# A change to a kernel

A Trainium2 kernel in raw Bass. Each change is traced through the code before it is run; then its result is given, and at the end why.

## The inputs

From the reference program:

~~~python
kernel_name = 'mk_gnn_preln_d2_gnn_r32_0f3869'
~~~

The reference program's inputs, by name, type and shape:

~~~text
x: float32 [3125, 64]
src: int32 [53125]
dst: int32 [53125]
edge_attr_16: float32 [53125, 16]
L0_gnn_W0: float32 [64, 64]
L0_gnn_b0: float32 [64]
L0_gnn_W1: float32 [64, 64]
L0_gnn_b1: float32 [64]
L0_gnn_W2: float32 [64, 64]
L0_gnn_b2: float32 [64]
L1_gnn_W_att1: float32 [144, 144]
L1_gnn_b_att1: float32 [144]
L1_gnn_W_att2: float32 [1, 144]
L1_gnn_b_att2: float32 [1]
L1_gnn_W_lin: float32 [64, 64]
L1_gnn_b_lin: float32 [64]
L1_gnn_W_ih: float32 [192, 64]
L1_gnn_b_ih: float32 [192]
L1_gnn_W_hh: float32 [192, 64]
L1_gnn_b_hh: float32 [192]
~~~

## The kernel

This version passes the check below. Parts that the changes do not touch are left out, as marked.

~~~python
import concourse.bass as bass
from concourse import mybir
from contextlib import ExitStack
F32 = mybir.dt.float32
BF16 = mybir.dt.bfloat16
F16 = mybir.dt.float16
I32 = mybir.dt.int32
ALU = mybir.AluOpType
ACT = mybir.ActivationFunctionType
AX = mybir.AxisListType
P = 128
N, D, ED, E = 3125, 64, 16, 53125
H1 = 2 * D + ED
# ... lines 14 to 18 left out
T = -(-E // P)
LAST_P = E // T
LAST_E = E - LAST_P * T
PAIR = 2 * P
NG = (E + NB * (PAIR - 1)) // PAIR
NG += NG % 4 and 4 - NG % 4
TT = 2 * NG
A_PART = (0, 0, 0, 1, 1, 1, 2, 2)
W_PART = (0, 1, 2, 0, 1, 2, 0, 1)
REC = 2 + len(A_PART) * ED // 2
TRASH = P * TT
WIN = 512
AC = NB * P
ACOLS = NB * AC + WIN
HW = H1 + 1
QL = HW + D
BIG = 2.0 ** 100
EPS = 1e-5
SPLIT3 = (0, 1, 2)
class Chain:
    def __init__(self, eng, sem, base=0):
        self.eng, self.sem, self.base, self.n = eng, sem, base, 0
    def link(self, ins):
        self.n += 1
        ins.then_inc(self.sem, 1)
        self.eng.wait_ge(self.sem, self.base + self.n)
    def step(self, idx, per):
# ... lines 46 to 53 stand in the diff
        step(i, i % unroll, lambda l, i=i: 0 <= i - l < count)
    if loops:
        with eng.Fori(0, loops) as r:
            for u in range(unroll):
                step(r * unroll + (head + u), u, lambda l: True)
    for i in range(head + loops * unroll, count + lag):
        step(i, i % unroll, lambda l, i=i: 0 <= i - l < count)
def node_parts():
    return (0, BN - BN % 16), (BN - BN % 16, BN)
def known(i):
    return isinstance(i, int)
def gnn_kernel(nc, x, src, dst, attr, w_gcn, b_gcn, w_att1t, b_att1, w_att2, b_att2, w_lint, b_lin,
               w_iht, b_ih, w_hht, b_hh, eye, upper, part_mask, out, dbg=None):
    dbg = dbg or {}
    table = nc.dram_tensor("edge_records", [TRASH + P, REC], F32, kind="Internal").ap()
    qtable = nc.dram_tensor("target_rows", [NB * P, QL], F32, kind="Internal").ap()
    with ExitStack() as ctx:
        def sb(name, shape, dt=F32):
            return ctx.enter_context(nc.sbuf_tensor(name, shape, dt))
        keep = dict(
            ident=sb("ident", [P, P]), identb=sb("identb", [P, P], BF16),
            upper=sb("upper_tri", [P, P]), ones=sb("ones", [P, P]), onesb=sb("onesb", [P, 1], BF16),
            iota=sb("iota_cols", [P, WIN], F16),
            x=sb("x_nodes", [P, NB, D]), h=sb("h_nodes", [P, NB, D]),
            bin_row=sb("bin_row", [1, NG + 8]),
            dinv=sb("dinv", [P, NB + 1]),
            wg=sb("w_gcn_sb", [D, 3, D]), bg=sb("b_gcn_sb", [P, 3, D]),
# ... lines 81 to 89 left out
def layernorm_relu(nc, v, ch, xin, hout, tmp, sq, st, eps_std_wait, sqrt_ready):
    ch.link(nc.vector.tensor_reduce(st[:, 0, :], xin, AX.X, ALU.add))
    ch.link(nc.vector.tensor_scalar(st[:, 0, :], st[:, 0, :], 1.0 / D, None, ALU.mult))
    ch.link(nc.vector.tensor_tensor(tmp, xin, st[:, 0, :].unsqueeze(2).to_broadcast([P, NB, D]), ALU.subtract))
    ch.link(nc.vector.tensor_tensor(sq, tmp, tmp, ALU.mult))
    ch.link(nc.vector.tensor_reduce(st[:, 1, :], sq, AX.X, ALU.add))
    nc.vector.tensor_scalar(st[:, 1, :], st[:, 1, :], 1.0 / D, EPS, ALU.mult, ALU.add).then_inc(sqrt_ready, 1)
    v.wait_ge(eps_std_wait, 1)
    ch.link(nc.vector.reciprocal(st[:, 3, :], st[:, 2, :]))
    ch.link(nc.vector.tensor_tensor(sq, tmp, st[:, 3, :].unsqueeze(2).to_broadcast([P, NB, D]), ALU.mult))
    ch.link(nc.vector.tensor_scalar(hout, sq, 0.0, None, ALU.max))
def rank_and_scatter(nc, ctx, keep, x, src, dst, attr, w_gcn, b_gcn, eye, upper, table, dbg):
    def sb(name, shape, dt=F32):
        return ctx.enter_context(nc.sbuf_tensor(name, shape, dt))
    def sem(name):
        return ctx.enter_context(nc.semaphore(name))
    UN = 16
    HALF = UN // 2
# ... lines 108 to 113 left out
    ring = sb("record_ring", [P, 2, HALF, REC])
    ring_i = sb("row_ring", [P, 2, HALF], I32)
    gate = sb("gate", [1, 2])
    with ExitStack() as c1:
# ... lines 118 to 128 left out
        hot = sb1("bin_hot", [P, NB, T])
# ... lines 130 to 138 left out
        pad = sb1("pad_records", [P, TT // 8, REC])
# ... lines 140 to 158 left out
        def edge_parts(dst_tile, dram, per):
# ... lines 160 to 164 left out
            rest = rest.unsqueeze(0)
            return [(dst_tile[0:main], full[0:main]), (dst_tile[main:LAST_P], full[main:LAST_P]),
                    (dst_tile[LAST_P:P, 0:LAST_E], rest)]
        with nc.Block() as block:
# ... lines 169 to 183 left out
            def _(act):
                act.dma_start(keep["ident"][:], eye).then_inc(loaded_const, 16)
# ... lines 186 to 193 left out
                nc.scalar.activation(keep["identb"][:], keep["ident"][:], ACT.Copy).then_inc(copied, 1)
# ... lines 195 to 198 left out
            def _(pool):
# ... lines 200 to 203 left out
                nc.gpsimd.iota(iota_b[:], [[1, NB]], base=0, channel_multiplier=0, allow_small_or_imprecise_dtypes=True)
                nc.gpsimd.iota(eidx[:], [[1, T]], base=0, channel_multiplier=T, allow_small_or_imprecise_dtypes=True)
                nc.gpsimd.iota(iota_g[:], [[1, NG]], base=0, channel_multiplier=0, allow_small_or_imprecise_dtypes=True)
                nc.gpsimd.iota(keep["iota"][:], [[1, WIN]], base=0, channel_multiplier=0,
# ... lines 208 to 218 left out
            def _(v):
# ... lines 220 to 226 left out
                nc.vector.tensor_scalar(int_a[:], src_i[:], float(DIV), None, ALU.mult)
                ch.link(nc.vector.tensor_scalar(int_b[:], dst_i[:], float(DIV), None, ALU.mult))
# ... lines 229 to 231 left out
                nc.vector.scalar_tensor_tensor(lo_f[:], f_a[:], float(-BN), src_i[:], ALU.mult, ALU.add)
                nc.vector.tensor_copy(dst_bin[:], int_b[:])
                nc.vector.scalar_tensor_tensor(dst_lo[:], int_b[:], float(-BN), dst_i[:], ALU.mult, ALU.add)
                nc.vector.scalar_tensor_tensor(dst_f[:], int_b[:], float(P - BN), dst_i[:], ALU.mult, ALU.add)
                v.wait_ge(pool_made, 1)
                ch.link(nc.vector.tensor_tensor(hot[:], f_a[:].unsqueeze(1).to_broadcast([P, NB, T]),
                                                iota_b[:].unsqueeze(2).to_broadcast([P, NB, T]), ALU.is_equal))
                hot2, cum2 = (a[:].rearrange("p b t -> p (b t)") for a in (hot, cum))
                ch.link(nc.vector.tensor_tensor_scan(cum2, hot2, hot2, 0.0, ALU.add, ALU.max))
                ch.link(nc.vector.tensor_copy(ends[:, 1:NB + 1], cum[:, :, T - 1]))
                nc.vector.tensor_tensor(cnt[:], ends[:, 1:NB + 1], ends[:, 0:NB], ALU.subtract).then_inc(counted, 1)
                v.wait_ge(prefixed, 1)
                ch.link(nc.vector.tensor_scalar(tot_i[:], ps_total[:], float(PAIR - 1), None, ALU.add))
                ch.link(nc.vector.tensor_scalar(tot_i[:], tot_i[:], 8, None, ALU.logical_shift_right))
                ch.link(nc.vector.tensor_copy(pairs[:], tot_i[:]))
                ch.link(nc.vector.tensor_tensor_scan(endp[:], pairs[:], pairs[:], 0.0, ALU.add, ALU.max))
                ch.link(nc.vector.tensor_tensor(off[:], endp[:], pairs[:], ALU.subtract))
                ch.link(nc.vector.tensor_scalar(off[:], off[:], float(PAIR), -1.0, ALU.mult, ALU.add))
                ch.link(nc.vector.tensor_tensor(off[:], off[:], ends[:, 0:NB], ALU.subtract))
                ch.link(nc.vector.tensor_tensor(off[:], off[:], ps_before[:], ALU.add))
                ch.link(nc.vector.tensor_tensor(cum[:], cum[:], off[:].unsqueeze(2).to_broadcast([P, NB, T]), ALU.add))
                ch.link(nc.vector.tensor_tensor(cum[:], cum[:], hot[:], ALU.mult))
                ch.link(nc.vector.tensor_reduce(f_a[:], cum[:].rearrange("p b t -> p t b"), AX.X, ALU.add))
# ... lines 255 to 259 left out
                ch.link(nc.vector.scalar_tensor_tensor(f_a[:], f_a[:], float(TT), f_b[:], ALU.mult, ALU.add))
                ch.link(nc.vector.tensor_scalar(f_b[:], eidx[:], float(E), None, ALU.is_ge))
                ch.link(nc.vector.scalar_tensor_tensor(f_b[:], eidx[:], float(TRASH - E), f_b[:], ALU.add, ALU.mult))
                ch.link(nc.vector.tensor_tensor(f_a[:], f_a[:], f_b[:], ALU.add))
                ch.link(nc.vector.tensor_copy(row_i[:], f_a[:]))
                c0 = cum[0:1, :, :].rearrange("p b t -> p (b t)")[:, 0:NG * NB].rearrange("p (g b) -> p g b", b=NB)
                ch.link(nc.vector.tensor_tensor(c0, iota_g[:].unsqueeze(2).to_broadcast([1, NG, NB]),
                                                endp[0:1, :].unsqueeze(1).to_broadcast([1, NG, NB]), ALU.is_ge))
                ch.link(nc.vector.tensor_reduce(f_b[0:1, 0:NG], c0, AX.X, ALU.add))
# ... lines 269 to 280 left out
    ps_deg = ctx.enter_context(nc.psum_tensor("ps_deg", [P, NB], F32))
    LOOPS = T // UN
    with nc.Block() as block:
        @block.vector
        def _(v):
            def half(i, k):
                t0 = i * UN + k * HALF
                if not known(i) or i >= 1:
                    v.wait_ge(scattered[k], i * (16 * HALF))
                ch = Chain(v, split, (i * 2 + k) * 3)
                bf = ring[:, k, :, 2:REC].bitcast(BF16).rearrange("p t (b c) -> p t b c", c=ED)
                a = attr_in[:, bass.ds(t0, HALF), :]
# ... lines 293 to 296 left out
                nc.vector.tensor_copy(ring_i[:, k, :], row_i[:, bass.ds(t0, HALF)])
                nc.vector.tensor_copy(ring[:, k, :, 0], dst_f[:, bass.ds(t0, HALF)])
                nc.vector.tensor_copy(ring[:, k, :, 1], lo_f[:, bass.ds(t0, HALF)])
                ch.link(nc.vector.tensor_copy(p0, a.unsqueeze(2).to_broadcast(s0)))
                ch.link(nc.vector.tensor_tensor(rest[:], a, p0[:, :, 0, :], ALU.subtract))
                ch.link(nc.vector.tensor_copy(p1, rest[:].unsqueeze(2).to_broadcast(s1)))
                nc.vector.tensor_tensor(p2, rest[:].unsqueeze(2).to_broadcast(s2), p1[:, :, 0:s2[2], :], ALU.subtract).then_inc(copied_ring, 1)
                if not known(i) or i >= 1:
                    v.wait_ge(lo_counted, i * 2 + k - 1)
                for t in range(HALF):
                    last = nc.vector.tensor_scalar(lo_hot[:, k, t, :], keep["iota"][:, 0:P], dst_lo[:, bass.ds(t0 + t, 1)], None, ALU.is_equal)
                last.then_inc(lo_hots, 1)
# ... lines 309 to 327 left out
        def _(pe):
            def half(i, k):
                pe.wait_ge(lo_hots, i * 2 + k + 1)
                for t in range(HALF):
                    first = known(i) and i + k + t == 0
                    last = nc.tensor.matmul(ps_deg[:], lo_hot[:, k, t, :], bin_hot[:, bass.ds(i * UN + k * HALF + t, 1), :],
                                            start=first, stop=False, skip_group_check=True)
                last.then_inc(lo_counted, 1)
# ... lines 336 to 341 left out
        def _(pool):
            def half(i, k):
# ... lines 344 to 346 left out
                nc.gpsimd.tensor_tensor(gate[:, 1:2], gate[:, 0:1], gate[:, 0:1], ALU.mult).then_inc(gated, 1)
# ... lines 348 to 368 left out
        self.eng, self.top = eng, top
# ... lines 370 to 374 left out
def adjacency_and_gcn(nc, ctx, keep, table, dbg):
    def sb(name, shape, dt=F32):
        return ctx.enter_context(nc.sbuf_tensor(name, shape, dt))
# ... lines 378 to 385 left out
    HG = NG // 2
    with ExitStack() as c1:
# ... lines 388 to 391 left out
        rec = adj[:, 0:2 * TT * REC].bitcast(F32).rearrange("p (t c) -> p t c", c=REC)
# ... lines 393 to 400 left out
        ps_t = c1.enter_context(nc.psum_tensor("ps_extremes", [P, 4, P], F32))
        ps_row = c1.enter_context(nc.psum_tensor("ps_rows", [1, 4, HG], F32))
# ... lines 403 to 409 left out
        with nc.Block() as block:
            @block.sync
            def _(sp):
                tv = table[0:TRASH, :].rearrange("(p t) c -> p t c", t=TT)
                for k in range(CH):
                    sp.dma_start(rec[:, k * TC:(k + 1) * TC, :], tv[:, k * TC:(k + 1) * TC, :]).then_inc(loaded[k], 16)
# ... lines 416 to 418 left out
            def _(pe):
                pe.wait_ge(to_pe, 1)
                for q in range(4):
                    last = nc.tensor.transpose(ps_t[0:HG, q, :], ext[:, q // 2, (q % 2) * HG:(q % 2 + 1) * HG], keep["ident"][:])
                last.then_inc(from_pe, 1)
                pe.wait_ge(to_pe, 2)
                for q in range(4):
                    last = nc.tensor.matmul(ps_row[0:1, q, :], mm[0:HG, q:q + 1], keep["ident"][0:HG, 0:HG], start=True, stop=True)
                last.then_inc(from_pe, 1)
# ... lines 428 to 430 left out
            def _(v):
# ... lines 432 to 443 left out
                nc.vector.tensor_reduce(ext[:, 1, :], dst_s[:], AX.X, ALU.max).then_inc(to_pe, 1)
                v.wait_ge(from_pe, 1)
                nc.vector.tensor_reduce(mm[0:HG, 0:2], ps_t[0:HG, 0:2, :], AX.X, ALU.min)
                nc.vector.tensor_reduce(mm[0:HG, 2:4], ps_t[0:HG, 2:4, :], AX.X, ALU.max).then_inc(to_pe, 1)
# ... lines 448 to 461 left out
    with ExitStack() as c2:
# ... lines 463 to 466 left out
        R = 2
# ... lines 468 to 471 left out
        ps = [c2.enter_context(nc.psum_tensor(f"ps_counts{k}", [P, WIN], F32)) for k in range(R)]
        cleared = sem2("adj_cleared")
        hots = sem2("hots_ready")
        counted = sem2("pair_counted")
        added = sem2("pair_added")
        far_hots, far_counted, far_added = sem2("far_hots"), sem2("far_counted"), sem2("far_added")
        vsteps = sem2("adj_vsteps")
        with nc.Block() as block:
# ... lines 480 to 484 left out
            def hot(v, g, u, target):
                for j in range(2):
                    nc.vector.tensor_scalar(src_hot[:, u, j, :], keep["iota"][:, 0:P], lo_s[:, bass.ds(g, 1), j], None, ALU.is_equal)
                    last = nc.vector.tensor_scalar(dst_hot[:, u, j, :], keep["iota"][:], target[:, bass.ds(g, 1), j], None, ALU.is_equal)
                return last
            def count(u):
                for j in range(2):
                    last = nc.tensor.matmul(ps[u][:], src_hot[:, u, j, :], dst_hot[:, u, j, :], start=(j == 0), stop=(j == 1))
                return last
            @block.vector
            def _(v):
# ... lines 496 to 498 left out
                step = AC + P
# ... lines 500 to 503 left out
                at = [None]
                def one(i, u, live):
                    if u == 0:
                        at[0] = load(win_i, i + LEAD - 1)
                    if live(0):
                        if not known(i) or i >= R:
                            v.wait_ge(counted, i - R + 1)
                        hot(v, i, u % R, rel_s).then_inc(hots, 1)
                    if live(1):
                        v.wait_ge(counted, i)
                        if not known(i) or i >= 2:
                            v.wait_ge(added, i - 1)
                        win = adj[:, bass.ds(at[0][u], WIN)]
                        nc.vector.tensor_tensor(win, win, ps[(u + 1) % R][:], ALU.add).then_inc(added, 1)
                run_steps(v, NG, 1, 4, one)
                v.wait_ge(added, NG)
            @block.tensor
            def _(pe):
                def one(i, u, live):
                    if live(0):
                        pe.wait_ge(hots, i + 1)
                        if not known(i) or i >= R:
                            pe.wait_ge(added, i - R + 1)
                        count(u % R).then_inc(counted, 1)
                run_steps(pe, NG, 0, 4, one)
        with nc.Block() as block:
            @block.vector
            def _(v):
                ch = Chain(v, vsteps, 3)
                wide = v.value_load(flag_i[0:1, 0:1], min_val=0, max_val=1)
                with v.If(wide != 0):
# ... lines 535 to 538 left out
                    with v.Fori(0, 7) as k:
                        with v.Fori(0, NG) as g:
                            v.load(load, bin_i[0:1, bass.ds(g + LEAD, 1)])
                            col = v.snap(load, min_val=0, max_val=(NB - 1) * AC)
                            hot(v, g, 0, far).then_inc(far_hots, 1)
                            v.wait_ge(far_counted, k * NG + g + 1)
                            win = adj[:, bass.ds(col + k * WIN, WIN)]
                            nc.vector.tensor_tensor(win, win, ps[0][:], ALU.add).then_inc(far_added, 1)
                            v.wait_ge(far_added, k * NG + g + 1)
                        nc.vector.tensor_scalar(far[:], far[:], float(-WIN), None, ALU.add).then_inc(far_hots, 1)
                        v.wait_ge(far_hots, (k + 1) * (NG + 1))
            @block.tensor
            def _(pe):
                wide = pe.value_load(flag_i[0:1, 0:1], min_val=0, max_val=1)
                with pe.If(wide != 0):
                    with pe.Fori(0, 7) as k:
                        with pe.Fori(0, NG) as g:
                            pe.wait_ge(far_hots, k * (NG + 1) + g + 1)
                            count(0).then_inc(far_counted, 1)
# ... lines 558 to 568 left out
    with nc.semaphore("split_vsteps") as vsteps, nc.Block() as block:
        @block.vector
        def _(v):
# ... lines 572 to 574 left out
            ch.link(nc.vector.tensor_tensor(h[:], h[:], h3[0][:, :, 0, :], ALU.subtract))
            ch.link(nc.vector.tensor_copy(h3[0][:, :, 1, :], h[:]))
            ch.link(nc.vector.tensor_tensor(h3[0][:, :, 2, :], h[:], h3[0][:, :, 1, :], ALU.subtract))
# ... lines 578 to 586 left out
def gcn_layer(nc, ctx, keep, adj, h3, h3_next, layer):
    def sb(name, shape, dt=F32):
        return ctx.enter_context(nc.sbuf_tensor(f"{name}_{layer}", shape, dt))
# ... lines 590 to 597 left out
    gathered, summed, turned, turned_c, multiplied, finished = (
        sem(x) for x in ("gathered", "summed", "turned", "turned_copied", "multiplied", "finished"))
    vsteps, zeroed = sem("layer_vsteps"), sem("agg_zeroed")
    last_layer = layer == 2
    with nc.Block() as block:
        @block.tensor
        def _(pe):
            def one(i, u, live):
                if live(0):
                    if not known(i) or i >= 2:
                        pe.wait_ge(summed, i - 1)
                    for k in range(NB):
                        last = nc.tensor.matmul(ps_agg[u][:], adj[:, bass.ds(i * P + k * AC, P)], h3[:, k, :, :],
                                                start=(k == 0), stop=(k == NB - 1))
                    last.then_inc(gathered, 1)
                if live(1):
                    pe.wait_ge(summed, i)
                    if not known(i) or i >= 3:
                        pe.wait_ge(turned_c, i - 2)
                    nc.tensor.transpose(ps_t[1 - u][:], agg[:, 1 - u, :], keep["ident"][:]).then_inc(turned, 1)
                if live(2):
                    pe.wait_ge(turned_c, i - 1)
                    if not known(i) or i >= 4:
                        pe.wait_ge(finished, i - 3)
                    nc.tensor.matmul(ps_o[u][:], agg_t[:, u, :], keep["wg"][:, layer, :], start=True, stop=True).then_inc(multiplied, 1)
            run_steps(pe, NB, 2, 2, one)
        @block.scalar
        def _(act):
            def one(i, u, live):
                if live(0):
                    act.wait_ge(turned, i + 1)
                    if not known(i) or i >= 2:
                        act.wait_ge(multiplied, i - 1)
                    nc.scalar.activation(agg_t[:, u, :], ps_t[u][0:D, :], ACT.Copy).then_inc(turned_c, 1)
            run_steps(act, NB, 0, 2, one)
        @block.vector
        def _(v):
# ... lines 635 to 637 left out
            def one(i, u, live):
                if live(0):
                    v.wait_ge(gathered, i + 1)
                    if not known(i) or i >= 2:
                        v.wait_ge(turned, i - 1)
                    nc.vector.tensor_reduce(agg[:, u, 0:D], ps_agg[u][:].rearrange("p s d -> p d s"), AX.X, ALU.add).then_inc(summed, 1)
                if live(2):
                    m = i - 2
                    dinv = keep["dinv"][:, bass.ds(m, 1)]
                    v.wait_ge(multiplied, i - 1)
                    ch.step(m, 2 if last_layer else 6)
                    r = res[:, u, :]
                    ch.link(nc.vector.scalar_tensor_tensor(r, ps_o[u][:], dinv, keep["bg"][:, layer, :], ALU.mult, ALU.add))
                    if last_layer:
                        xm = keep["x"][:, bass.ds(m, 1), :]
                        ch.link(nc.vector.tensor_tensor(xm, xm, res[:, u:u + 1, :], ALU.add))
                        nc.vector.memset(res[0:1, u, 0:1], 0.0).then_inc(finished, 1)
                    else:
                        part = [h3_next[:, bass.ds(m, 1), k, :] for k in range(3)]
                        r3 = res[:, u:u + 1, :]
                        ch.link(nc.vector.tensor_scalar(r, r, 0.0, dinv, ALU.max, ALU.mult))
                        ch.link(nc.vector.tensor_copy(part[0], r3))
                        ch.link(nc.vector.tensor_tensor(r3, r3, part[0], ALU.subtract))
                        ch.link(nc.vector.tensor_copy(part[1], r3))
                        ch.link(nc.vector.tensor_tensor(part[2], r3, part[1], ALU.subtract))
                        nc.vector.memset(res[0:1, u, 0:1], 0.0).then_inc(finished, 1)
                    ch.end()
            run_steps(v, NB, 2, 2, one)
class Bins:
    def __init__(self, eng, count):
        self.eng = eng
        self.regs = [eng.alloc_register(f"bin{k}") for k in range(count)]
    def __call__(self, row, at):
        self.eng.load(self.regs, row[0:1, bass.ds(at, len(self.regs))])
        return [self.eng.snap(r, min_val=0, max_val=NB - 1) for r in self.regs]
def attention(nc, ctx, keep, table, qtable, w_att1t, b_att1, w_att2, b_att2, w_lint, b_lin,
              w_iht, b_ih, w_hht, b_hh, part_mask, out, dbg):
    def sb(name, shape, dt=F32):
        return ctx.enter_context(nc.sbuf_tensor(name, shape, dt))
# ... lines 677 to 689 left out
def node_tables(nc, ctx, keep, p3, gi, w_edge, w2, w_hh, qtable, w_att1t, b_att1, w_att2, b_att2,
                w_lint, b_lin, w_iht, b_ih, w_hht, b_hh, part_mask):
    def sb(name, shape, dt=F32):
        return ctx.enter_context(nc.sbuf_tensor(name, shape, dt))
# ... lines 694 to 696 left out
    Q1, ONE, L1 = HW + 3 * D, 2 * H1 + 1 + 3 * D, 2 * HW + 3 * D
    w_node = sb("w_node", [D + 1, L1 + D])
    ql = sb("target_values", [P, NB, QL])
# ... lines 700 to 704 left out
    ps_t = [ctx.enter_context(nc.psum_tensor(f"ps_ht{k}", [P, P], F32)) for k in range(2)]
    ps_a = [ctx.enter_context(nc.psum_tensor(f"ps_source{k}", [P, HW], F32)) for k in range(2)]
    ps_q = [ctx.enter_context(nc.psum_tensor(f"ps_target{k}", [P, 3 * D + QL], F32)) for k in range(2)]
    weights, zeroed, normed, var_r, std_r, vsteps = (
        sem(x) for x in ("node_weights", "node_zeroed", "node_normed", "var_ready2", "std_ready2", "node_vsteps"))
    tiled, turned, turned_c, made, kept_a, kept_p, stored = (
        sem(x) for x in ("tiled", "h_turned_ready", "h_turned_copied", "made", "kept_act", "kept_parts", "stored"))
    loads = [(w_node[0:D, A1:A1 + H1], w_att1t[0:D, :]), (w_node[0:D, G1:G1 + 3 * D], w_iht),
             (w_node[0:D, Q1:Q1 + H1], w_att1t[D + ED:H1, :]), (w_node[0:D, L1:L1 + D], w_lint),
             (w_node[D:D + 1, A1:A1 + H1], b_att1.unsqueeze(0)),
             (w_node[D:D + 1, G1:G1 + 3 * D], b_ih.unsqueeze(0)),
             (w_node[D:D + 1, L1:L1 + D], b_lin.unsqueeze(0)),
             *((we[k * ED:(k + 1) * ED, 0:H1], w_att1t[D:D + ED, :]) for k in range(len(W_PART))),
             (mask[:], part_mask), (w2[:, 0:H1], w_att2[0, :].partition_broadcast(P)),
             (w2[:, H1:HW], b_att2.partition_broadcast(P)),
             (w_hh[0:D, :], w_hht), (w_hh[D:D + 1, :], b_hh.unsqueeze(0))]
    NW = len(loads)
    with nc.Block() as block:
# ... lines 723 to 735 left out
        def _(act):
# ... lines 737 to 740 left out
            def one(i, u, live):
                if live(0):
                    if not known(i) or i >= 2:
                        act.wait_ge(turned, i - 1)
                    nc.scalar.activation(tile[:, u:u + 1, 0:D], keep["h"][:, bass.ds(i, 1), :], ACT.Copy).then_inc(tiled, 1)
                if live(1):
                    act.wait_ge(turned, i)
                    if not known(i) or i >= 3:
                        act.wait_ge(made, i - 2)
                    nc.scalar.activation(h_t[0:D, 1 - u, :], ps_t[1 - u][0:D, :], ACT.Copy).then_inc(turned_c, 1)
                if live(2):
                    m = i - 2
                    act.wait_ge(made, i - 1)
                    nc.scalar.activation(gi[:, bass.ds(m, 1), :], ps_q[u][:, 0:3 * D].unsqueeze(1), ACT.Copy)
                    nc.scalar.activation(ql[:, bass.ds(m, 1), :], ps_q[u][:, 3 * D:].unsqueeze(1), ACT.Copy).then_inc(kept_a, 1)
            run_steps(act, NB, 2, 2, one)
        @block.tensor
        def _(pe):
            pe.wait_ge(weights, 16 * NW)
            pe.wait_ge(zeroed, 2)
            def one(i, u, live):
                if live(0):
                    pe.wait_ge(tiled, i + 1)
                    if not known(i) or i >= 2:
                        pe.wait_ge(turned_c, i - 1)
                    nc.tensor.transpose(ps_t[u][:], tile[:, u, :], keep["ident"][:]).then_inc(turned, 1)
                if live(1):
                    pe.wait_ge(turned_c, i)
                    if not known(i) or i >= 3:
# ... lines 770 to 774 left out
            run_steps(pe, NB, 1, 2, one)
        @block.vector
        def _(v):
            ch = Chain(v, vsteps)
            ch.link(nc.vector.memset(w_node[:], 0.0))
            nc.vector.memset(we[:, H1:HW], 0.0)
# ... lines 781 to 785 left out
            ch.link(nc.vector.tensor_copy(we_p[:, 0, :], we[:]))
            ch.link(nc.vector.tensor_tensor(we_r[:], we[:], we_p[:, 0, :], ALU.subtract))
            ch.link(nc.vector.tensor_copy(we_p[:, 1, :], we_r[:]))
            ch.link(nc.vector.tensor_tensor(we_p[:, 2, :], we_r[:], we_p[:, 1, :], ALU.subtract))
            ch.link(nc.vector.tensor_scalar(we[:], we_p[:, 0, :], mask[:, 0:1], None, ALU.mult))
            ch.link(nc.vector.scalar_tensor_tensor(we[:], we_p[:, 1, :], mask[:, 1:2], we[:], ALU.mult, ALU.add))
            ch.link(nc.vector.scalar_tensor_tensor(w_edge[:], we_p[:, 2, :], mask[:, 2:3], we[:], ALU.mult, ALU.add))
            before = ch.n
            ch.step(0, 3)
            def one(i, u, live):
                if live(0):
                    v.wait_ge(made, i + 1)
                    ch.base, ch.n = before + i * 3, 0
                    part = [p3[:, bass.ds(i, 1), k, :] for k in range(3)]
                    r = rest[:, u:u + 1, :]
                    ps = ps_a[u][:].unsqueeze(1)
                    ch.link(nc.vector.tensor_scalar(part[0], ps, 1.0, None, ALU.mult))
                    ch.link(nc.vector.tensor_tensor(r, ps, part[0], ALU.subtract))
                    ch.link(nc.vector.tensor_copy(part[1], r))
                    nc.vector.tensor_tensor(part[2], r, part[1], ALU.subtract).then_inc(kept_p, 1)
                    ch.end()
            run_steps(v, NB, 0, 2, one)
def edge_attention(nc, ctx, keep, p3, w_edge, w2, acc, table, qtable):
    def sb(name, shape, dt=F32):
        return ctx.enter_context(nc.sbuf_tensor(name, shape, dt))
    def sem(name):
# ... lines 812 to 842 stand in the diff
    ps_src = psum("ps_src", [P, 2, P])
    ps_top = psum("ps_top", [P, 2], n=1)[0]
    ps_sum = psum("ps_sum", [P, D + 1], n=1)[0]
# ... lines 846 to 855 stand in the diff
            eng.wait_ge(sem, i - back + 1)
    tview = table[0:TRASH, :].rearrange("(p t) c -> p t c", t=TT)
    with nc.Block() as block:
        @block.sync
# ... lines 860 to 886 stand in the diff
            bins = Bins(pe, U)
            at = [None]
            def one(i, u, live):
# ... lines 890 to 896 stand in the diff
                        nc.tensor.transpose(ps_turn[w % 2][:, j, :], hot[:, w, j, :], keep["identb"][:])
                    for j in range(2):
# ... lines 899 to 905 stand in the diff
                        for k in SPLIT3:
                            nc.tensor.matmul(ps_hid[w % 2][:, j, :], turn[:, w, j, :], p3[:, bass.ds(at[0][u], 1), k, :],
                                             start=(k == 0), stop=False)
# ... lines 909 to 924 stand in the diff
                                                    start=(k == 0), stop=(k == 1))
# ... lines 926 to 974 stand in the diff
            nc.vector.memset(top[:], -BIG)
            nc.vector.memset(acc[:], 0.0)
            nc.vector.memset(bin_i[:], 0).then_inc(setup, 1)
            v.wait_ge(setup, 1)
            nc.vector.tensor_copy(bin_i[0:1, AHEAD:AHEAD + NG], keep["bin_row"][0:1, 0:NG]).then_inc(setup, 1)
            v.wait_ge(setup, 2)
            v.sem_inc(ready, 1)
            bins = Bins(v, U + 5)
            at = [None]
# ... lines 984 to 1008 stand in the diff
                    done(v, hidden, i, 3)
                    v.wait_ge(gathered[w], (i - 3 - w) * (32 // U) + 32)
                    done(v, scored, i, 4)
# ... lines 1012 to 1059 stand in the diff
    def sem(name):
        return ctx.enter_context(nc.semaphore(name))
    msg, gh = sb("message", [P, NB, D]), sb("gates_msg", [P, NB, 3 * D])
    den, has = sb("den", [P, NB]), sb("has_edge", [P, NB])
    tile, m_t = sb("msg_tile", [P, 2, P]), sb("msg_turned", [D + 1, 2, P])
    rz, nn, t1 = sb("rz", [P, NB, 2 * D]), sb("nn", [P, NB, D]), sb("gru_t1", [P, NB, D])
    ps_t = [ctx.enter_context(nc.psum_tensor(f"ps_mt{k}", [P, P], F32)) for k in range(2)]
    ps_g = [ctx.enter_context(nc.psum_tensor(f"ps_gates{k}", [P, 3 * D], F32)) for k in range(2)]
    zeroed, begun, vsteps, tiled, turned, turned_c, made, kept, summed, gated, pre_n, n_done, stored = (
        sem(x) for x in ("gru_zeroed", "msg_ready", "gru_vsteps", "gru_tiled", "gru_turned", "gru_turned_c", "gru_made",
                         "gru_kept", "gru_summed", "gru_gated", "gru_pre_n", "gru_n", "out_stored"))
    x, h = keep["x"], keep["h"]
    with nc.Block() as block:
        @block.gpsimd
        def _(pool):
            nc.gpsimd.memset(tile[:], 0.0).then_inc(zeroed, 1)
        @block.scalar
        def _(act):
            act.wait_ge(begun, 1)
            act.wait_ge(zeroed, 2)
            def one(i, u, live):
                if live(0):
                    if not known(i) or i >= 2:
                        act.wait_ge(turned, i - 1)
                    nc.scalar.activation(tile[:, u:u + 1, 0:D], msg[:, bass.ds(i, 1), :], ACT.Copy).then_inc(tiled, 1)
                if live(1):
                    act.wait_ge(turned, i)
                    if not known(i) or i >= 3:
                        act.wait_ge(made, i - 2)
                    nc.scalar.activation(m_t[0:D, 1 - u, :], ps_t[1 - u][0:D, :], ACT.Copy).then_inc(turned_c, 1)
            run_steps(act, NB, 1, 2, one)
            act.wait_ge(summed, 1)
# ... lines 1092 to 1095 left out
        def _(pe):
            def one(i, u, live):
                if live(0):
                    pe.wait_ge(tiled, i + 1)
                    if not known(i) or i >= 2:
                        pe.wait_ge(turned_c, i - 1)
                    nc.tensor.transpose(ps_t[u][:], tile[:, u, :], keep["ident"][:]).then_inc(turned, 1)
                if live(1):
                    pe.wait_ge(turned_c, i)
                    if not known(i) or i >= 3:
                        pe.wait_ge(kept, i - 2)
                    nc.tensor.matmul(ps_g[1 - u][:], m_t[:, 1 - u, :], w_hh[:], start=True, stop=True).then_inc(made, 1)
            run_steps(pe, NB, 1, 2, one)
        @block.vector
        def _(v):
# ... lines 1111 to 1115 left out
            nc.vector.tensor_tensor(msg[:], acc[:, :, 1:D + 1], den[:].unsqueeze(2).to_broadcast([P, NB, D]), ALU.mult).then_inc(begun, 1)
            def one(i, u, live):
                if live(0):
                    v.wait_ge(made, i + 1)
                    nc.vector.tensor_scalar(gh[:, bass.ds(i, 1), :], ps_g[u][:].unsqueeze(1), 1.0, None, ALU.mult).then_inc(kept, 1)
            run_steps(v, NB, 0, 2, one)
            v.wait_ge(kept, NB)
            nc.vector.tensor_tensor(rz[:], gi[:, :, 0:2 * D], gh[:, :, 0:2 * D], ALU.add).then_inc(summed, 1)
            v.wait_ge(gated, 1)
            ch.link(nc.vector.tensor_tensor(t1[:], rz[:, :, 0:D], gh[:, :, 2 * D:3 * D], ALU.mult))
            nc.vector.tensor_tensor(nn[:], t1[:], gi[:, :, 2 * D:3 * D], ALU.add).then_inc(pre_n, 1)
            v.wait_ge(n_done, 1)
            z = rz[:, :, D:2 * D]
            ch.link(nc.vector.tensor_tensor(t1[:], msg[:], nn[:], ALU.subtract))
            ch.link(nc.vector.tensor_tensor(t1[:], t1[:], z, ALU.mult))
            ch.link(nc.vector.tensor_tensor(t1[:], t1[:], nn[:], ALU.add))
            ch.link(nc.vector.tensor_tensor(t1[:], t1[:], h[:], ALU.subtract))
            ch.link(nc.vector.tensor_tensor(t1[:], t1[:], has[:].unsqueeze(2).to_broadcast([P, NB, D]), ALU.mult))
            ch.link(nc.vector.tensor_tensor(t1[:], t1[:], h[:], ALU.add))
            ch.link(nc.vector.tensor_tensor(x[:], x[:], t1[:], ALU.add))
# ... lines 1136 to 1143 left out
_OUT = ((N, D), "float32")
def kernel(x, src, dst, edge_attr_16, L0_gnn_W0, L0_gnn_b0, L0_gnn_W1, L0_gnn_b1, L0_gnn_W2, L0_gnn_b2,
# ... lines 1146 to 1150 left out
    def turned(w):
        return np.ascontiguousarray(np.asarray(w).T)
    arrays = dict(
# ... lines 1154 to 1156 left out
        w_att1t=turned(L1_gnn_W_att1), b_att1=L1_gnn_b_att1, w_att2=L1_gnn_W_att2, b_att2=L1_gnn_b_att2,
        w_lint=turned(L1_gnn_W_lin), b_lin=L1_gnn_b_lin, w_iht=turned(L1_gnn_W_ih), b_ih=L1_gnn_b_ih,
        w_hht=turned(L1_gnn_W_hh), b_hh=L1_gnn_b_hh,
# ... lines 1160 to 1163 left out
    ins, args = {}, {}
    for name, a in arrays.items():
        a = np.ascontiguousarray(a)
        ins[f"in_{name}"] = a
        args[name] = nc.dram_tensor(f"in_{name}", a.shape, mybir.dt.from_np(a.dtype), kind="ExternalInput").ap()
    args["out"] = nc.dram_tensor("out_0", _OUT[0], F32, kind="ExternalOutput").ap()
    gnn_kernel(nc, **args)
    r = run_bass_kernel_spmd(nc, [ins], core_ids=[0])
    return r.results[0]["out_0"]
~~~

## The check

Each version is built for the chip and then run in the instruction-level simulator with its race detector on. The run must end, and the outputs must be finite and agree with the reference within bounds. A version can fail by a data race, a semaphore race, a deadlock, NaN or inf, wrong values, a read of memory that it has not written, or a refusal by the build. The simulator fills memory that was never written with NaN and refuses most reads of bytes that still belong to an earlier tile.

## Change 1, to the kernel above

~~~diff
--- before.py
+++ after.py
@@ -46,8 +46,9 @@
         self.base, self.n, self.per = idx * per, 0, per
     def end(self):
         assert self.n == self.per, (self.n, self.per)
-def run_steps(eng, count, lag, unroll, step):
-    head = -(-(2 * unroll + lag) // unroll) * unroll
+def run_steps(eng, count, lag, unroll, step, head=None):
+    if head is None:
+        head = -(-(2 * unroll + lag) // unroll) * unroll
     head = min(head, count - count % unroll)
     loops = (count - head) // unroll
     for i in range(head):
@@ -812,31 +813,30 @@
         return ctx.enter_context(nc.semaphore(name))
     def psum(name, shape, dt=F32, n=2):
         return [ctx.enter_context(nc.psum_tensor(f"{name}{k}", shape, dt)) for k in range(n)]
-    U = 8
+    U = 16
+    R = 8
     GR = 4
     AHEAD = 16
     bin_i = sb("bin_at2", [1, NG + 3 * AHEAD], I32)
-    rec = sb("rec_ring", [P, 2 * U, REC])
+    rec = sb("rec_ring", [P, 2 * R, REC])
     idx = sb("idx_ring", [P, 2 * U], I32)
     rows = sb("row_ring2", [P, 2 * U, QL])
     gate = sb("gate2", [1, 2])
-    hot = sb("hot", [P, 8, 2, P], BF16)
-    hot32 = sb("hot32", [P, 4, 2, P])
+    hot = sb("hot", [P, R, 2, P], BF16)
     neg = sb("neg", [P, 4, 2, P], BF16)
-    turn = sb("turn", [P, 8, 4, P], BF16)
+    turn = sb("turn", [P, R, 4, P], BF16)
     hid = sb("hidden_sum", [P, 2, HW])
     junk = sb("hidden_relu", [P, 2, 2, HW])
-    score = sb("score", [P, 8, 2])
-    by_src = sb("by_src", [P, 2, 2, P])
+    score = sb("score", [P, 4, 2])
+    by_src = sb("by_src", [P, R, 2, P])
     mx = sb("mx", [P, 4])
     mx2 = sb("mx2", [P, 4])
     parts = sb("top_parts", [P, 4, 2], BF16)
     new = sb("top_new", [P, 4])
-    rise = sb("top_rise", [P, 4])
+    rise = sb("top_rise", [P, R])
     scale = sb("scale", [P, 4])
-    arg = sb("arg", [P, 4, 2])
-    ew = sb("edge_weight", [P, 4, 2])
-    val = sb("weighted", [P, 2, 2, D + 1])
+    shift = sb("shift", [P, 4, 2])
+    weight = sb("edge_weight", [P, 4, 2, P])
     top = sb("top", [P, NB])
     ps_turn = psum("ps_turn", [P, 4, P], BF16)
     ps_hid = psum("ps_hid", [P, 2, HW])
@@ -846,10 +846,10 @@
     ready, setup, idx_ready, gated = (sem(x) for x in ("att_ready", "att_setup", "idx_ready", "gated2"))
     rec_in = [sem(f"rec_in{k}") for k in range(2)]
     gathered = [sem(f"gathered{k}") for k in range(U)]
-    (hots, turned, turned_c, negated, hidden, added, scored, laid, by_source, topped, top_back, floated, args,
-     weighed, valued, aggregated, summed) = (
+    (hots, turned, turned_c, negated, hidden, added, scored, laid, by_source, topped, top_back,
+     shifts, weighed, aggregated, summed) = (
         sem(x) for x in ("hots2", "turned2", "turned_c2", "negated", "hidden", "hid_added", "scored", "laid", "by_source",
-                         "topped", "top_back", "floated", "args", "weighed", "valued", "aggregated", "summed2"))
+                         "topped", "top_back", "shifts", "weighed", "aggregated", "summed2"))
     c_top = sem("c_top")
     def done(eng, sem, i, back):
         if not known(i) or i >= back:
@@ -860,27 +860,27 @@
         def _(sp):
             def one(i, u, live):
                 if u % GR == 0:
-                    h = u // GR
-                    if not known(i) or i >= U:
-                        sp.wait_ge(turned, i - U + GR)
-                        sp.wait_ge(hots, i - U + GR)
-                        sp.wait_ge(idx_ready, i - U + GR)
+                    h = u // GR % 2
+                    if not known(i) or i >= R:
+                        sp.wait_ge(turned, i - R + GR)
+                        sp.wait_ge(hots, i - R + GR)
+                        sp.wait_ge(idx_ready, i - R + GR)
                     sp.dma_start(rec[:, 2 * GR * h:2 * GR * (h + 1), :], tview[:, bass.ds(i * 2, 2 * GR), :]).then_inc(rec_in[h], 16)
-            run_steps(sp, NG, 0, U, one)
+            run_steps(sp, NG, 0, U, one, head=U)
             for h in range(2):
-                sp.wait_ge(rec_in[h], 16 * (NG // U))
+                sp.wait_ge(rec_in[h], 16 * (NG // R))
         @block.gpsimd
         def _(pool):
             pool.wait_ge(ready, 1)
             def one(i, u, live):
                 done(pool, gated, i, 1)
-                done(pool, valued, i, U)
+                done(pool, aggregated, i, U)
                 pool.wait_ge(idx_ready, i - u % GR + GR)
                 nc.gpsimd.tensor_tensor(gate[:, 1:2], gate[:, 0:1], gate[:, 0:1], ALU.mult).then_inc(gated, 1)
                 for t in (2 * u, 2 * u + 1):
                     pool.indirect_dma_start(rows[:, t, :], None, qtable[:, :],
                                             bass.IndirectOffsetOnAxis(ap=idx[:, t:t + 1], axis=0)).then_inc(gathered[u], 16)
-            run_steps(pool, NG, 0, U, one)
+            run_steps(pool, NG, 0, U, one, head=U)
         @block.tensor
         def _(pe):
             pe.wait_ge(ready, 1)
@@ -890,7 +890,7 @@
                 if u == 0:
                     at[0] = bins(bin_i, i + AHEAD - 2)
                 if live(1):
-                    w = (u - 1) % U
+                    w = (u - 1) % R
                     done(pe, hots, i, 1)
                     done(pe, turned_c, i, 3)
                     for j in range(2):
@@ -899,7 +899,7 @@
                         last = nc.tensor.transpose(ps_turn[w % 2][:, 2 + j, :], rec[:, 2 * w + j, 2:REC].bitcast(BF16), keep["identb"][:])
                     last.then_inc(turned, 1)
                 if live(2):
-                    w = (u - 2) % U
+                    w = (u - 2) % R
                     done(pe, turned_c, i, 2)
                     done(pe, added, i, 4)
                     for j in range(2):
@@ -909,16 +909,16 @@
                         last = nc.tensor.matmul(ps_hid[w % 2][:, j, :], turn[:, w, 2 + j, :], w_edge[:], start=False, stop=True)
                     last.then_inc(hidden, 1)
                 if live(4):
-                    w = (u - 4) % U
+                    w = (u - 4) % R
                     done(pe, laid, i, 4)
                     done(pe, topped, i, 6)
                     for j in range(2):
-                        last = nc.tensor.transpose(ps_src[w % 2][:, j, :], by_src[:, w % 2, j, :], keep["ident"][:])
+                        last = nc.tensor.transpose(ps_src[w % 2][:, j, :], by_src[:, w, j, :], keep["ident"][:])
                     last.then_inc(by_source, 1)
                 if live(6):
-                    w = (u - 6) % U
+                    w = (u - 6) % R
                     done(pe, topped, i, 6)
-                    done(pe, args, i, 7)
+                    done(pe, shifts, i, 7)
                     for j in range(2):
                         for k in range(2):
                             last = nc.tensor.matmul(ps_top[:, j:j + 1], turn[:, w, j, :], parts[:, w % 4, k:k + 1],
@@ -926,49 +926,46 @@
                     last.then_inc(top_back, 1)
                 if live(9):
                     w = (u - 9) % U
-                    done(pe, valued, i, 9)
-                    done(pe, floated, i, 9)
+                    done(pe, weighed, i, 9)
                     done(pe, summed, i, 10)
                     for j in range(2):
-                        last = nc.tensor.matmul(ps_sum[:], hot32[:, w % 4, j, :], val[:, w % 2, j, :],
+                        last = nc.tensor.matmul(ps_sum[:], weight[:, w % 4, j, :], rows[:, 2 * w + j, H1:QL],
                                                 start=(j == 0), stop=(j == 1))
                     last.then_inc(aggregated, 1)
-            run_steps(pe, NG, 9, U, one)
+            run_steps(pe, NG, 9, U, one, head=U)
         @block.scalar
         def _(act):
             act.wait_ge(ready, 1)
             def one(i, u, live):
+                if live(8):
+                    w = (u - 8) % R
+                    done(act, shifts, i, 8)
+                    done(act, summed, i, 12)
+                    done(act, aggregated, i, 12)
+                    for j in range(2):
+                        nc.scalar.activation(weight[:, w % 4, j, :], by_src[:, w, j, :], ACT.Exp, bias=shift[:, w % 4, j:j + 1])
+                    nc.scalar.activation(scale[:, w % 4:w % 4 + 1], rise[:, w:w + 1], ACT.Exp, scale=-1.0).then_inc(weighed, 1)
                 if live(1):
-                    w = (u - 1) % U
-                    done(act, hots, i, 1)
-                    done(act, laid, i, 5)
-                    nc.scalar.activation(neg[:, w % 4, :, :], hot[:, w, :, :], ACT.Copy, bias=-BIG, scale=BIG).then_inc(negated, 1)
-                if live(6):
-                    w = (u - 6) % U
-                    done(act, aggregated, i, 10)
-                    nc.scalar.activation(hot32[:, w % 4, :, :], hot[:, w, :, :], ACT.Copy).then_inc(floated, 1)
-                if live(1):
-                    w = (u - 1) % U
+                    w = (u - 1) % R
                     done(act, turned, i, 1)
                     done(act, top_back, i, 9)
                     nc.scalar.activation(turn[:, w, :, :], ps_turn[w % 2][:], ACT.Copy).then_inc(turned_c, 1)
                 if live(3):
-                    w = (u - 3) % U
+                    w = (u - 3) % R
                     done(act, scored, i, 3)
                     done(act, negated, i, 3)
-                    done(act, by_source, i, 5)
+                    done(act, by_source, i, 11)
+                    done(act, weighed, i, 11)
                     for j in range(2):
-                        last = nc.scalar.activation(by_src[:, w % 2, j, :], neg[:, w % 4, j, :], ACT.Identity,
-                                                    bias=score[:, w, j:j + 1])
+                        last = nc.scalar.activation(by_src[:, w, j, :], neg[:, w % 4, j, :], ACT.Identity,
+                                                    bias=score[:, w % 4, j:j + 1])
                     last.then_inc(laid, 1)
-                if live(7):
-                    w = (u - 7) % U
-                    done(act, args, i, 7)
-                    done(act, summed, i, 11)
-                    done(act, valued, i, 11)
-                    nc.scalar.activation(scale[:, w % 4:w % 4 + 1], rise[:, w % 4:w % 4 + 1], ACT.Exp, scale=-1.0)
-                    nc.scalar.activation(ew[:, w % 4, :], arg[:, w % 4, :], ACT.Exp).then_inc(weighed, 1)
-            run_steps(act, NG, 7, U, one)
+                if live(1):
+                    w = (u - 1) % R
+                    done(act, hots, i, 1)
+                    done(act, laid, i, 5)
+                    nc.scalar.activation(neg[:, w % 4, :, :], hot[:, w, :, :], ACT.Copy, bias=-BIG, scale=BIG).then_inc(negated, 1)
+            run_steps(act, NG, 8, U, one, head=U)
         @block.vector
         def _(v):
             nc.vector.memset(gate[:], 1.0)
@@ -984,25 +981,23 @@
             def one(i, u, live):
                 if u == 0:
                     at[0] = bins(bin_i, i + AHEAD - 10)
-                w5, w7, w8, w10 = ((u - k) % U for k in (5, 7, 8, 10))
-                s5 = w5 % 4
-                if live(5):
-                    b5 = top[:, bass.ds(at[0][u + 5], 1)]
+                s5 = (u - 5) % 4
+                def top_at(back):
+                    return top[:, bass.ds(at[0][u + 10 - back], 1)]
                 def top_step(n):
                     v.wait_ge(c_top, (i - 5) * 6 + n)
                 if live(0):
                     if u % GR == 0:
-                        h = u // GR
-                        v.wait_ge(rec_in[h], (i - u) * (16 // U) + 16)
+                        h = u // GR % 2
+                        v.wait_ge(rec_in[h], (i - u) * (16 // R) + 16 * (u // R + 1))
                         if not known(i) or i >= U:
                             for k in range(GR):
-                                v.wait_ge(gathered[h * GR + k], (i - u) * (32 // U))
-                        nc.vector.tensor_copy(idx[:, 2 * GR * h:2 * GR * (h + 1)], rec[:, 2 * GR * h:2 * GR * (h + 1), 0]).then_inc(idx_ready, GR)
-                    done(v, turned, i, 8)
-                    done(v, floated, i, 8)
-                    done(v, negated, i, 8)
+                                v.wait_ge(gathered[u + k], (i - u) * (32 // U))
+                        nc.vector.tensor_copy(idx[:, 2 * u:2 * u + 2 * GR], rec[:, 2 * GR * h:2 * GR * (h + 1), 0]).then_inc(idx_ready, GR)
+                    done(v, turned, i, R)
+                    done(v, negated, i, R)
                     for j in range(2):
-                        last = nc.vector.tensor_scalar(hot[:, u, j, :], keep["iota"][:, 0:P], rec[:, 2 * u + j, 1:2], None, ALU.is_equal)
+                        last = nc.vector.tensor_scalar(hot[:, u % R, j, :], keep["iota"][:, 0:P], rec[:, 2 * (u % R) + j, 1:2], None, ALU.is_equal)
                     last.then_inc(hots, 1)
                 if live(3):
                     w = (u - 3) % U
@@ -1012,48 +1007,43 @@
                     nc.vector.tensor_tensor(hid[:], ps_hid[w % 2][:], rows[:, 2 * w:2 * w + 2, 0:HW], ALU.add).then_inc(added, 1)
                 if live(6):
                     done(v, topped, i, 6)
-                    nc.vector.tensor_scalar(top[:, bass.ds(at[0][u + 4], 1)], new[:, (s5 - 1) % 4:(s5 - 1) % 4 + 1], 1.0, None, ALU.mult).then_inc(c_top, 1)
+                    nc.vector.tensor_scalar(top_at(6), new[:, (s5 - 1) % 4:(s5 - 1) % 4 + 1], 1.0, None, ALU.mult).then_inc(c_top, 1)
                 if live(5):
                     done(v, by_source, i, 5)
-                    nc.vector.tensor_reduce(mx[:, s5:s5 + 1], ps_src[w5 % 2][:].rearrange("p j e -> p (j e)"), AX.X, ALU.max).then_inc(c_top, 1)
+                    nc.vector.tensor_reduce(mx[:, s5:s5 + 1], ps_src[(u - 5) % 2][:].rearrange("p j e -> p (j e)"), AX.X, ALU.max).then_inc(c_top, 1)
                 if live(3):
                     w = (u - 3) % U
                     done(v, added, i, 3)
+                    done(v, laid, i, 7)
                     for j in range(2):
                         last = nc.vector.scalar_tensor_tensor(junk[:, w % 2, j, :], hid[:, j, :], 0.0, w2[:], ALU.max, ALU.mult,
-                                                              accum_out=score[:, w, j:j + 1])
+                                                              accum_out=score[:, w % 4, j:j + 1])
                     last.then_inc(scored, 1)
                 if live(5):
                     top_step(1)
-                    nc.vector.tensor_tensor(mx2[:, s5:s5 + 1], mx[:, s5:s5 + 1], b5, ALU.max).then_inc(c_top, 1)
-                if live(7):
-                    done(v, top_back, i, 7)
-                    for j in range(2):
-                        last = nc.vector.tensor_scalar(arg[:, w7 % 4, j:j + 1], score[:, w7, j:j + 1], ps_top[:, j:j + 1], 64.0,
-                                                       ALU.subtract, ALU.min)
-                    last.then_inc(args, 1)
-                if live(5):
-                    top_step(2)
-                    nc.vector.tensor_copy(parts[:, s5, 0:1], mx2[:, s5:s5 + 1]).then_inc(c_top, 1)
-                if live(8):
-                    done(v, weighed, i, 8)
-                    done(v, aggregated, i, 10)
-                    nc.vector.tensor_tensor(val[:, w8 % 2, :, :], rows[:, 2 * w8:2 * w8 + 2, H1:QL],
-                                            ew[:, w8 % 4, :].unsqueeze(2).to_broadcast([P, 2, D + 1]), ALU.mult).then_inc(valued, 1)
-                if live(5):
-                    top_step(3)
-                    nc.vector.tensor_tensor(parts[:, s5, 1:2], mx2[:, s5:s5 + 1], parts[:, s5, 0:1], ALU.subtract).then_inc(c_top, 1)
+                    nc.vector.tensor_tensor(mx2[:, s5:s5 + 1], mx[:, s5:s5 + 1], top_at(5), ALU.max).then_inc(c_top, 1)
                 if live(10):
+                    w = (u - 10) % 4
                     done(v, aggregated, i, 10)
                     done(v, summed, i, 11)
                     a = acc[:, bass.ds(at[0][u], 1), :]
-                    nc.vector.scalar_tensor_tensor(a, a, scale[:, w10 % 4:w10 % 4 + 1], ps_sum[:].unsqueeze(1), ALU.mult, ALU.add).then_inc(summed, 1)
+                    nc.vector.scalar_tensor_tensor(a, a, scale[:, w:w + 1], ps_sum[:].unsqueeze(1), ALU.mult, ALU.add).then_inc(summed, 1)
+                if live(5):
+                    top_step(2)
+                    nc.vector.tensor_scalar(parts[:, s5, 0:1], mx2[:, s5:s5 + 1], -1.0, None, ALU.mult).then_inc(c_top, 1)
+                    top_step(3)
+                    nc.vector.scalar_tensor_tensor(parts[:, s5, 1:2], mx2[:, s5:s5 + 1], -1.0, parts[:, s5, 0:1], ALU.mult, ALU.subtract).then_inc(c_top, 1)
+                if live(7):
+                    w = (u - 7) % 4
+                    done(v, top_back, i, 7)
+                    done(v, weighed, i, 11)
+                    nc.vector.tensor_scalar(shift[:, w, :], ps_top[:], 1.0, None, ALU.mult).then_inc(shifts, 1)
                 if live(5):
                     top_step(4)
-                    nc.vector.tensor_tensor(new[:, s5:s5 + 1], parts[:, s5, 0:1], parts[:, s5, 1:2], ALU.add).then_inc(c_top, 1)
+                    nc.vector.scalar_tensor_tensor(new[:, s5:s5 + 1], parts[:, s5, 0:1], -1.0, parts[:, s5, 1:2], ALU.mult, ALU.subtract).then_inc(c_top, 1)
                     top_step(5)
-                    nc.vector.tensor_tensor(rise[:, s5:s5 + 1], new[:, s5:s5 + 1], b5, ALU.subtract).then_inc(topped, 1)
-            run_steps(v, NG, 10, U, one)
+                    nc.vector.tensor_tensor(rise[:, (u - 5) % R:(u - 5) % R + 1], new[:, s5:s5 + 1], top_at(5), ALU.subtract).then_inc(topped, 1)
+            run_steps(v, NG, 10, U, one, head=U)
 def gru(nc, ctx, keep, gi, w_hh, acc, out):
     def sb(name, shape, dt=F32):
         return ctx.enter_context(nc.sbuf_tensor(name, shape, dt))
~~~

### Trace

1. Hunks in order.
- `run_steps` gains `head=None`.
- Buffers: `U` 8→16 with new `R = 8`. `rec`, `hot`, `turn`, `by_src` and `rise` get R slots. `rows` and `idx` get 2·16 columns, `score` 4. `hot32`, `val`, `arg`, `ew` go. `shift` and `weight` arrive.
- Semaphores: `floated`, `args`, `valued` go, `shifts` arrives, and `gathered` has 16.
- SP, Pool: half index `u // GR % 2`, waits in R, and Pool waits on `aggregated`.
- PE: slots mod R; the last matmul takes `weight` and `rows[..., H1:QL]`.
- ACT: the exp moves to `live(8)` and writes `weight`; `neg` goes last.
- DVE: signs of `parts` flip, `shift` copies `ps_top`, the `val` product goes, and the `acc` update moves up.

2. Loop counts. `N = 3125` and nodes in bins point to NB = 25 (its line is left out). Then NG = (53125 + 25·255)//256 = 232, a multiple of 4. With unroll 16, `head = min(16, 224)` = 16, loops = 13 covering i = 16..223, and the tail is 224..231+lag. Inside the loop `known(i)` is false, so every `done` waits from i = 16 on. The largest back is 16, giving `aggregated >= 1` at i = 16, never a negative target. `lambda l: True` also holds, since i − 10 ≥ 6. The shorter head is sound.

3. Record ring. SP fills h = 0,1,0,1 at i = 0,4,8,12. At i = 8 it waits `turned`, `hots`, `idx_ready` ≥ 4, the three readers of groups 0..3. DVE waits `(i - u)*2 + 16*(u//R+1)`: i = 0 gives 16, i = 8 gives 32, i = 16 gives 48, i = 224 gives 464. These are the 1st, 2nd, 3rd and 29th transfers of h = 0. SP's closing wait is 16·(232//8) = 464, which agrees. Only one transfer per half is outstanding, so no partial count can satisfy a wait.

4. Index and row rings. `idx[:, 2u:2u+8]` tops out at 24..32 of 32. Before rewriting, `gathered[u + k] >= (i-u)*2` asks 32 per earlier trip, both gathers of each slot. The use in `live(3)`, `(i-3-w)*2+32`, is 32 at the first trip and 64 at the second. The Trainium skill warns that two DMAs sharing a semaphore give meaning only to the full count. Here the full 32 is awaited, and the next pair of that slot is issued only after `aggregated` has passed g = i−16, so the sum cannot be filled early. Rows are read by DVE (`hid`) and PE (final matmul); the `aggregated` wait follows both, as aggregation of g comes after `added` of g through scored, laid, by_source and topped.

5. Bin registers. DVE loads 21 from column i+6 at u = 0, so entry k is g = i−10+k. `top_at(5)` at u = 15 takes entry 20, the last. `top_at(6)` takes u+4. The last load is at i = 240, columns 246..267 of 280. PE's last load is 254..270. In bounds. Whether 21 registers plus loop and address temporaries fit the DVE sequencer is not settled: the Trainium skill does not give a register count.

6. Does the new weight compute the same thing? `neg` is 0 at the edge's source and −2^100 elsewhere, so `by_src` is score or about −2^100. `parts` now holds −mx2 split in two: p0 = bf16(−mx2), and p1 = mx2·(−1) − p0. `new` = −p0 − p1. `ps_top` = Σ hot·(p0+p1) = −new at the edge's source, copied to `shift`. Hence `Exp(by_src + shift)` is exp(score − new) at the hit and 0 elsewhere. The matmul over edges gives Σ weight·row, equal to the old one-hot times scaled row. The removed clamp at 64 served padding edges, whose one-hot row is empty; now their whole weight row is exp(−2^100) = 0. A node with no edge has p0 = 2^100, finite, multiplied by a zero one-hot. `rise` of 2^100 gives scale 0 against `acc` = 0. No NaN appears.

7. ACT `live(8)` hazards at step i, g = i−8. `shifts >= i-7` brings shift g. `rise` slot (u−8)%8 was written by DVE before `topped` g, which precedes top_back and so shifts g. `by_src` of g is this engine's own write, but laid→by_source→topped→shifts orders its completion. `weight` and `scale` slots (4) were last used by g = i−12: waits `aggregated, 12` and `summed, 12`. These match.

8. Reuse of the other slots.
- `by_src` at g = i−3 replaces g = i−11: `by_source, 11` and `weighed, 11`.
- `rise` at DVE g = i−5 replaces i−13: `done(v, weighed, i, 11)` earlier in that step covers it.
- `shift` g = i−7 replaces i−11: the same wait.
- `score` (4) at g = i−3 replaces i−7: the added `laid, i, 7`. `by_src` is now its only outside reader.
- `hot` g = i replaces i−8: `turned` and `negated` with R.
- `turn` g = i−1 replaces i−9: `top_back, 9`.
- `neg` g = i−1 replaces i−5: `laid, 5`.
- `parts` g = i−5 replaces i−9, and is now written before this step's `top_back` wait. Step i−1 already waited `top_back >= i-7`, which covers i−9.

9. Counting `c_top`. Per group: mx, mx2, parts0, parts1, new, then the top write one step later, six in all. At i = 5 targets 1..5 are met by exactly those. At i = 6 the top write brings 6, mx 7, and `top_step(1)` asks 7, so `mx2` sees the updated `top`. Holds.

10. PSUM. Eight one-bank tensors as before. `ps_top` is rewritten after `shifts >= i-6`, i.e. g = i−7 copied. `ps_sum` is rewritten after `summed` of i−10. `ps_src` alternates, with `topped` of i−6 awaited. No two engines meet in a bank. Operands: fp32 `weight` against fp32 `rows[..., 144:209]`, 65 columns, matching `ps_sum`. The `shift` copy has one PSUM input.

11. Deadlock question. DVE step i needs PE up to i−1 (hidden, by_source, top_back, aggregated) and ACT up to i−3. PE step i needs ACT i−1 and DVE i (`shifts` of i−7, `summed` of i−10). ACT step i needs DVE i and PE i (`turned` of i−1, issued first in PE's step). Pool g needs PE step i−7 and the idx copy at its group start; DVE needs Pool only up to i−3. Every arrow goes back or runs SP→DVE→PE→ACT or DVE→Pool within a step: no cycle. In the tail, ACT at i = 239 asks `shifts >= 232`, the final count.

12. Space: rows +13376 bytes, by_src +6144, hot32 replaced by an equal weight, val −1040; about 18.5 KB. The adjacency tensor (about 161 KB) could not have coexisted with the old rings and tables, so room remains.

13. Weighing: no fault found. The riskiest new access is ACT re-reading `by_src` five steps after writing it, while PE reads it too; `done(act, weighed, i, 11)` with `done(act, by_source, i, 11)` closes the reuse. The residual doubt is register pressure from `Bins(v, U + 5)` at build. The forecast is a pass.

Verdict before the run: it passes the check (chance of passing: 79 in 100).

### Result

The version passed the check.

## Why change 1 passed

A near version failed with a data race:

~~~text
RaceCondition: Single-core race (core 0)
WRITE(top_rise) without proper synchronization with prior op READ(top_rise) which is Activation instruction #218, but this WRITE is only synchronized with Activation instructions through #214.
Prior Instruction I-7183 : ACT Activation out=[dt.float32@scale_set:[[4, 128], [1, 1]]] in=[dt.float32@top_rise_set:[[4, 128], [1, 1]], 0, -1, 0] func=ActivationFunctionType.Exp  update:S[weighed]++1
Current Instruction I-8103 : DVE TensorTensor wait:S[c_top]>=29 out=[dt.float32@top_rise_set:[[4, 128], [1, 1]]] in=[dt.float32@top_new_set:[[4, 128], [1, 1]], dt.float32@top_set:R[DVE_tmp_8092][[25, 128], [1, 1]]] op=AluOpType.subtract  update:S[topped]++1
~~~

From that version to this one:

~~~diff
--- before.py
+++ after.py
@@ -834,5 +834,5 @@
     parts = sb("top_parts", [P, 4, 2], BF16)
     new = sb("top_new", [P, 4])
-    rise = sb("top_rise", [P, 4])
+    rise = sb("top_rise", [P, R])
     scale = sb("scale", [P, 4])
     shift = sb("shift", [P, 4, 2])
@@ -945,5 +945,5 @@
                     for j in range(2):
                         nc.scalar.activation(weight[:, w % 4, j, :], by_src[:, w, j, :], ACT.Exp, bias=shift[:, w % 4, j:j + 1])
-                    nc.scalar.activation(scale[:, w % 4:w % 4 + 1], rise[:, w % 4:w % 4 + 1], ACT.Exp, scale=-1.0).then_inc(weighed, 1)
+                    nc.scalar.activation(scale[:, w % 4:w % 4 + 1], rise[:, w:w + 1], ACT.Exp, scale=-1.0).then_inc(weighed, 1)
                 if live(1):
                     w = (u - 1) % R
@@ -1043,5 +1043,5 @@
                     nc.vector.scalar_tensor_tensor(new[:, s5:s5 + 1], parts[:, s5, 0:1], -1.0, parts[:, s5, 1:2], ALU.mult, ALU.subtract).then_inc(c_top, 1)
                     top_step(5)
-                    nc.vector.tensor_tensor(rise[:, s5:s5 + 1], new[:, s5:s5 + 1], top_at(5), ALU.subtract).then_inc(topped, 1)
+                    nc.vector.tensor_tensor(rise[:, (u - 5) % R:(u - 5) % R + 1], new[:, s5:s5 + 1], top_at(5), ALU.subtract).then_inc(topped, 1)
             run_steps(v, NG, 10, U, one, head=U)
 def gru(nc, ctx, keep, gi, w_hh, acc, out):
~~~

The tight place is the reuse of `rise`. At step i the vector engine writes group i−5, and the scalar engine reads a group's `rise` only at its own `live(8)`, three steps later.

With eight columns the write replaces group i−13. The first reuse is i = 13, where `done(v, weighed, i, 11)`, issued earlier in the same step, asks `weighed` ≥ 3, while group 0 needs only 1. In general it asks i−10 where i−12 is enough.

The near version had `sb("top_rise", [P, 4])`, so the write replaced group i−9 and needed `weighed` ≥ i−8. In its message, `S[c_top]>=29` is 4·6+5, so group 4 at i = 9, overwriting group 0. At i = 9 the `weighed` wait (back 11) and the `aggregated` wait (back 10) are both skipped. In steady state they still reach only group i−10, one short.

The message's limit, "through #214", fits the code: it is likely the second `laid` activation of group 4, followed by `neg`, two `weight` exps and the `scale` exp #218. The deciding rule, from the message, is that an overwrite must be ordered after the earlier read on another engine; the counts come from the code.

On a chip. No chip run of this version is shown, and a pass in the simulator leaves that open.

The trace in hindsight. Step 8 decided it: "`rise` at DVE g = i−5 replaces i−13: `done(v, weighed, i, 11)` earlier in that step covers it" holds because `rise` has eight columns; the near version had the same wait but four columns, and there the wait fell short. Step 13 ranked the re-read of `by_src` as riskiest; its waits do hold, but the message shows `rise` was the place that broke. The build settles the register doubt of steps 5 and 13 and the space doubt of step 12. Step 2's 25 bins rested on a left-out line and agrees with the message's `top` pattern of 25. Step 12's adjacency size and lifetime, and step 6's padding rows, rested on left-out lines.

To carry over. When a pipelined ring's consumer moves to a later stage, recount for each ring which group the write replaces and whether the writer's completed waits reach that group's last reader. Do it also at the first reuse, where waits guarded by the step number may still be skipped.
